# Reordering the last batch's normalisation and quantisation in the FFN tail, and separate PSUM banks for the last down projections

A Trainium2 kernel in raw Bass, reviewed for correctness before it was run.

## The reference

~~~python
import numpy as np
import jax
import jax.numpy as jnp
def _softmax(x, axis=-1):
    return jax.nn.softmax(x, axis=axis)
def _gelu(x):
    return jax.nn.gelu(x, approximate=True)
def _silu(x):
    return jax.nn.silu(x)
def _sigmoid(x):
    return jax.nn.sigmoid(x)
def _layernorm(x, axis=-1, eps=1e-05):
    m = jnp.mean(x, axis=axis, keepdims=True)
    v = jnp.var(x, axis=axis, keepdims=True)
    return (x - m) / jnp.sqrt(v + eps)
def _scatter_add(tgt, idx, src, axis=0):
    return tgt.at[idx].add(src)
def _segment_sum(src, seg, n):
    return jax.ops.segment_sum(src, seg, n)
kernel_name = 'mk_seq_preln_d1_jaxref_r8_87dfdf'
def setup_inputs(seed: int=0):
    np.random.seed(seed)
    _w = jnp.asarray
    def _L0_attn_setup():
        import jax, jax.numpy as jnp
        import numpy as np
        B, N, D = (4, 256, 128)
        H, HD = (16, 64)
        MAX_SEQ = 512
        INNER = H * HD
        def _rope_tables(n, head_dim):
            inv_freq = 1.0 / 10000.0 ** (jnp.arange(0, head_dim, 2, dtype=jnp.float32) / head_dim)
            pos = jnp.arange(n, dtype=jnp.float32)
            ang = pos[:, None] * inv_freq[None, :]
            return (jnp.sin(ang), jnp.cos(ang))
        key = jax.random.key(seed)
        ks = jax.random.split(key, 5)
        s = 0.02
        return {'x': jax.random.normal(ks[0], (B, N, D), dtype=jnp.float32), 'ln_gamma': jnp.ones((D,), jnp.float32), 'ln_beta': jnp.zeros((D,), jnp.float32), 'w_qkv': jax.random.normal(ks[1], (D, 3 * INNER), dtype=jnp.float32) * s, 'w_out': jax.random.normal(ks[2], (INNER, D), dtype=jnp.float32) * s, 'b_out': jnp.zeros((D,), jnp.float32)}
    _L0_attn_in = _L0_attn_setup()
    def _L0_ffn_setup():
        import jax, jax.numpy as jnp
        import numpy as np
        BLOCK = 16
        _GRID = jnp.array([0.0, 0.5, 1.0, 1.5, 2.0, 3.0, 4.0, 6.0], dtype=jnp.float32)
        _MID = jnp.array([0.25, 0.75, 1.25, 1.75, 2.5, 3.5, 5.0], dtype=jnp.float32)
        def fp4_quant_dequant(x):
            shape = x.shape
            xb = x.reshape(shape[:-1] + (shape[-1] // BLOCK, BLOCK))
            scale = jnp.max(jnp.abs(xb), axis=-1, keepdims=True) / 6.0
            scale = jnp.maximum(scale, jnp.float32(1e-12))
            xn = xb / scale
            idx = jnp.searchsorted(_MID, jnp.abs(xn))
            q = _GRID[idx] * jnp.sign(xn) * scale
            return q.reshape(shape)
        def fp4_linear(x, w):
            xq = fp4_quant_dequant(x)
            wq = fp4_quant_dequant(w)
            return jnp.einsum('bsk,nk->bsn', xq, wq)
        key = jax.random.key(seed)
        k1, k2, k3, k4 = jax.random.split(key, 4)
        H, I = (128, 352)
        x = jax.random.normal(k1, (4, 512, H), dtype=jnp.float32)
        w_gate = jax.random.normal(k2, (I, H), dtype=jnp.float32) * 0.02
        w_up = jax.random.normal(k3, (I, H), dtype=jnp.float32) * 0.02
        w_down = jax.random.normal(k4, (H, I), dtype=jnp.float32) * 0.02
        return {'x': x, 'w_gate': w_gate, 'w_up': w_up, 'w_down': w_down}
    _L0_ffn_in = _L0_ffn_setup()
    _d = {'L0_attn_x': _L0_attn_in['x'], 'L0_attn_ln_gamma': _L0_attn_in['ln_gamma'], 'L0_attn_ln_beta': _L0_attn_in['ln_beta'], 'L0_attn_w_qkv': _L0_attn_in['w_qkv'], 'L0_attn_w_out': _L0_attn_in['w_out'], 'L0_attn_b_out': _L0_attn_in['b_out'], 'L0_ffn_w_gate': _L0_ffn_in['w_gate'], 'L0_ffn_w_up': _L0_ffn_in['w_up'], 'L0_ffn_w_down': _L0_ffn_in['w_down']}
    _x0 = _d['L0_attn_x']
    _d['L0_attn_x'] = jax.random.normal(jax.random.fold_in(jax.random.key(seed), 1), (4, 1024, 128), dtype=_x0.dtype)
    del _x0
    return _d
def reference(L0_attn_x, L0_attn_ln_gamma, L0_attn_ln_beta, L0_attn_w_qkv, L0_attn_w_out, L0_attn_b_out, L0_ffn_w_gate, L0_ffn_w_up, L0_ffn_w_down):
    def _L0_attn_ref(x, ln_gamma, ln_beta, w_qkv, w_out, b_out):
        import jax, jax.numpy as jnp
        import numpy as np
        B, N, D = (4, 256, 128)
        H, HD = (16, 64)
        MAX_SEQ = 512
        INNER = H * HD
        def _rope_tables(n, head_dim):
            inv_freq = 1.0 / 10000.0 ** (jnp.arange(0, head_dim, 2, dtype=jnp.float32) / head_dim)
            pos = jnp.arange(n, dtype=jnp.float32)
            ang = pos[:, None] * inv_freq[None, :]
            return (jnp.sin(ang), jnp.cos(ang))
        b, n, d = x.shape
        mu = jnp.mean(x, axis=-1, keepdims=True)
        var = jnp.var(x, axis=-1, keepdims=True)
        xn = (x - mu) / jnp.sqrt(var + 1e-05) * ln_gamma + ln_beta
        qkv = xn @ w_qkv
        q, k, v = jnp.split(qkv, 3, axis=-1)
        def to_heads(t):
            return t.reshape(b, n, H, HD).transpose(0, 2, 1, 3)
        q, k, v = (to_heads(q), to_heads(k), to_heads(v))
        sin, cos = _rope_tables(n, HD)
        sin = sin[None, None]
        cos = cos[None, None]
        half = HD // 2
        def rotate(t):
            t1, t2 = (t[..., :half], t[..., half:])
            return jnp.concatenate([t1 * cos - t2 * sin, t2 * cos + t1 * sin], axis=-1)
        qr, kr = (rotate(q), rotate(k))
        scale = HD ** (-0.5)
        scores = jnp.einsum('bhid,bhjd->bhij', qr, kr) * scale
        probs = jax.nn.softmax(scores, axis=-1)
        out = jnp.einsum('bhij,bhjd->bhid', probs, v)
        out = out.transpose(0, 2, 1, 3).reshape(b, n, INNER)
        return out @ w_out + b_out
    def _L0_ffn_ref(x, w_gate, w_up, w_down):
        import jax, jax.numpy as jnp
        import numpy as np
        BLOCK = 16
        _GRID = jnp.array([0.0, 0.5, 1.0, 1.5, 2.0, 3.0, 4.0, 6.0], dtype=jnp.float32)
        _MID = jnp.array([0.25, 0.75, 1.25, 1.75, 2.5, 3.5, 5.0], dtype=jnp.float32)
        def fp4_quant_dequant(x):
            shape = x.shape
            xb = x.reshape(shape[:-1] + (shape[-1] // BLOCK, BLOCK))
            scale = jnp.max(jnp.abs(xb), axis=-1, keepdims=True) / 6.0
            scale = jnp.maximum(scale, jnp.float32(1e-12))
            xn = xb / scale
            idx = jnp.searchsorted(_MID, jnp.abs(xn))
            q = _GRID[idx] * jnp.sign(xn) * scale
            return q.reshape(shape)
        def fp4_linear(x, w):
            xq = fp4_quant_dequant(x)
            wq = fp4_quant_dequant(w)
            return jnp.einsum('bsk,nk->bsn', xq, wq)
        gate = fp4_linear(x, w_gate)
        y = fp4_linear(x, w_up)
        h = jax.nn.silu(gate) * y
        return fp4_linear(h, w_down)
    x = L0_attn_x
    x = x + _L0_attn_ref(_layernorm(x, axis=-1), L0_attn_ln_gamma, L0_attn_ln_beta, L0_attn_w_qkv, L0_attn_w_out, L0_attn_b_out)
    x = x + _L0_ffn_ref(_layernorm(x, axis=-1), L0_ffn_w_gate, L0_ffn_w_up, L0_ffn_w_down)
    return x
_drawn_inputs = setup_inputs
def setup_inputs(seed=0):
    import zlib
    import numpy as np
    out = dict(_drawn_inputs(seed))
    spreads = {'L0_attn_ln_gamma': (1.0, 0.6),
     'L0_attn_ln_beta': (0.0, 0.473),
     'L0_attn_b_out': (0.0, 0.1)}
    factors = {'L0_attn_w_qkv': 3.289,
     'L0_attn_w_out': 3.333,
     'L0_ffn_w_gate': 5.669,
     'L0_ffn_w_up': 5.512,
     'L0_ffn_w_down': 5.537}
    for name, (base, spread) in spreads.items():
        noise = np.random.default_rng([zlib.crc32(name.encode()), seed]).standard_normal(out[name].shape)
        drawn = base * np.exp(spread * noise) if base else spread * noise
        out[name] = jnp.asarray(drawn.astype(out[name].dtype))
    for name, factor in factors.items():
        out[name] = (out[name] * factor).astype(out[name].dtype)
    return out
~~~

## The kernel before

This version passed the check below.

Parts that the change does not touch are left out, as marked.

~~~python
import itertools
from contextlib import ExitStack
import numpy as np
import concourse.bass as bass
from concourse import mybir
F32 = mybir.dt.float32
F32R = mybir.dt.float32r
I32 = mybir.dt.int32
ALU = mybir.AluOpType
ACT = mybir.ActivationFunctionType
AX = mybir.AxisListType
PART = 128
BATCH, TOKENS, D = 4, 1024, 128
HEADS, HD = 16, 64
INNER = HEADS * HD
FFN = 352
BLOCK = 16
EPS = 1e-5
SCALE = HD ** -0.5
TILES = BATCH * TOKENS // PART
TPB = TOKENS // PART
PPB = HEADS // 2
PAIRS = BATCH * PPB
JT = TOKENS // PART
CH = 512
RING = 8
STEPS = 2 * JT
HALF = TPB // 2
SETS = 3
FIRST_KEYS = 2
QUARTER = CH // 2
KSL = [(0, 128), (128, 128), (256, FFN - 256)]
GT = 4
GROUPS = TILES // GT
ROUND_C = 1.5 * 2.0 ** 22
TIES_DOWN = 1.0 - 2.0 ** -22
EXPONENT = 0x7F800000
RSQRT_SEED = 0x5F3759DF
def wait(engine, semaphore, value):
    if value > 0:
        engine.wait_ge(semaphore, value)
def each(scale, blocks):
    return scale[:, 0:blocks].unsqueeze(2).broadcast_to([PART, blocks, BLOCK])
def block_program(nc, ctx, x_d, gamma_d, beta_d, wqkv_d, wout_d, bout_d, wg_d, wu_d, wd_d,
                  cos_d, sin_d, ident_d, sums_d, recips_d, out_d):
    def sb(name, shape, dt=F32):
        return ctx.enter_context(nc.sbuf_tensor(name, shape, dt))
    def sem(name):
        return ctx.enter_context(nc.semaphore(name))
# ... lines 50 to 85 left out
    qrecip = sb("qrecip", [PART, 96])
    qscale = sb("qscale", [PART, 96])
    wgT = sb("wgT", [PART, FFN])
    wuT = sb("wuT", [PART, FFN])
    wdT = sb("wdT", [PART, 3, D])
    flat = "p a n -> p (a n)"
    probs_flat = probs[:, :].rearrange("p r a n -> p (r a n)")
    ln_stats = ln_columns[:, 0:6 * TILES].rearrange("p (t s) -> p t s", s=6)
    ln_mean, ln_var, ln_tmp0, ln_tmp1, ln_tmp2, ln_rstd, ln_shift = (
        ln_columns[:, (6 + i) * TILES:(7 + i) * TILES] for i in range(7))
    W_COLS = 6 * D + FFN
    w_raw, w_quant = probs_flat[:, 0:2 * TOKENS], probs_flat[:, 2 * TOKENS:4 * TOKENS]
    w_work = psum_keys[:, :].rearrange("p c a n -> p (c a n)")
    yT = xnT
    y_val = [xnT[:, g * CH:(g + 1) * CH] for g in range(GROUPS)]
    tanh_all = probs_flat[:, 0:GT * FFN]
    h_all = [probs_flat[:, (1 + r) * GT * FFN:(2 + r) * GT * FFN] for r in range(3)]
    hT = probs_flat[:, 4 * GT * FFN:4 * GT * FFN + GT * 3 * PART]
    h_exp = [t[:, :].rearrange("p c a n -> p (c a n)")[:, 0:GT * FFN] for t in (psum_keys, first_sum)]
    st = [ctx.enter_context(nc.psum_tensor(f"st{i}", [PART, 2, CH], F32)) for i in range(2)]
    mx = ctx.enter_context(nc.psum_tensor("mx", [PART, 2, CH], F32))
    ms = ctx.enter_context(nc.psum_tensor("ms", [PART, CH], F32))
    po = ctx.enter_context(nc.psum_tensor("po", [PART, CH], F32))
    halves = [st[0][:, c] for c in range(2)]
    gate_up, hT_banks = [mx, st[1]], [ms, halves[1]]
    h_amax, h_recip = (halves[0][:, i * PART:i * PART + GT * FFN // BLOCK] for i in range(2))
    ln_in, tables_in, bout_in = sem("ln_in"), sem("tables_in"), sem("bout_in")
    x_in, ffw_in = [sem(f"x{b}_in") for b in range(BATCH)], sem("ffw_in")
    step = sem("step")
    const_done, one_rows_done = sem("const_done"), sem("one_rows_done")
    bias_added = sem("bias_added")
    xn_done, xnT_ps, xnT_done = sem("xn_done"), sem("xnT_ps"), sem("xnT_done")
    wq_done, wT_ps, wT_done = sem("wq_done"), sem("wT_ps"), sem("wT_done")
    pair_in, wout_in = [sem("even_pair_in"), sem("odd_pair_in")], sem("wout_in")
    mx_full, mx_free, ms_full, ms_free = (sem(n) for n in ("mx_full", "mx_free", "ms_full", "ms_free"))
    po_copied = sem("po_copied")
    cos_done, swap_in = sem("cos_done"), [sem("swap_k_in"), sem("swap_q_in")]
    rotated, hi_done, lo_done = sem("rotated"), sem("hi_done"), sem("lo_done")
    mask_done, key_part = sem("mask_done"), sem("key_part")
    maxcol_done = sem("maxcol_done")
    st_ps, exp_done, pv_ps, key_sum = sem("st_ps"), sem("exp_done"), sem("pv_ps"), sem("key_sum")
    recip_done, norm_done = sem("recip_done"), sem("norm_done")
    sums_out, sums_in, recips_out, recips_in = (sem(n) for n in ("sums_out", "sums_in", "recips_out", "recips_in"))
    stats_done, roots_begun, seeds_done, rstd_done = (sem(n) for n in ("stats_done", "roots_begun", "seeds_done",
                                                                       "rstd_done"))
    y_normalised, y_max_done, y_scale_done = sem("y_normalised"), sem("y_max_done"), sem("y_scale_done")
    y_recip_done, y_scaled, y_exp_done = sem("y_recip_done"), sem("y_scaled"), sem("y_exp_done")
    w_val_done, y_val_done, yq_done = sem("w_val_done"), sem("y_val_done"), sem("yq_done")
    h_own_done = sem("h_own_done")
# ... lines 135 to 137 left out
    UNITS = (
# ... lines 139 to 145 left out
    FIRST, LAST_P = -2, PAIRS
# ... lines 147 to 160 left out
    def read_out(engine, unit):
        engine.wait_ge(ms_free, order_of[unit] + 1)
    def keys_added(P, c):
        return (JT - FIRST_KEYS - 1) * (2 * P + c)
    ATTENTION_ROWS = slice(TPB, TILES)
    def batch_rows(b):
        return slice(b * TPB, (b + 1) * TPB)
    def over_pairs(pair, after={}):
        for P in range(FIRST, LAST_P + 1):
            pair(P)
            if P in after:
                after[P]()
    def over_groups(group, after={}):
        for g in range(GROUPS):
            group(g, g % 2)
# ... lines 176 to 181 left out
    def _(sp):
# ... lines 183 to 188 left out
        sp.dma_start(beta[:, :], beta_d.rearrange("(d a) -> d a", a=1)).then_inc(ln_in, 16)
        wait(sp, const_done, 1)
        for m, w in enumerate((wg_d, wu_d)):
            for c, (k0, kn) in enumerate(KSL):
                sp.dma_start(w_raw[0:kn, (3 * m + c) * D:(3 * m + c + 1) * D],
                             w[k0:k0 + kn, :]).then_inc(ffw_in, 16)
        sp.dma_start(w_raw[:, 6 * D:6 * D + FFN], wd_d).then_inc(ffw_in, 16)
        def load_pair(X):
# ... lines 197 to 219 left out
        def return_reciprocals(F, c):
# ... lines 221 to 223 left out
            sp.wait_ge(recips_out, 16 * n + 16)
            wait(sp, norm_done, n - 1)
            for a in range(2):
                sp.dma_start(rsum[HD * a:HD * a + HD, bass.ts(c, CH)],
                             recips_d[c, a * CH:(a + 1) * CH].partition_broadcast(HD)).then_inc(recips_in, 16)
        def pair(P):
            F, L = P - 1, P + 2
# ... lines 231 to 258 left out
    def _(pool):
# ... lines 260 to 295 left out
        def y_scales(g):
            pool.wait_ge(y_max_done, g + 1)
            nc.gpsimd.tensor_scalar(y_scale[:, g % 2], y_amax[:, g % 2], 1.0 / 6.0, 1e-12, ALU.mult, ALU.max)\
              .then_inc(y_scale_done, 1)
        def scale_y(g):
            pool.wait_ge(y_recip_done, g + 1)
            link(nc.gpsimd.tensor_scalar(y_recip[:, g % 2], y_recip[:, g % 2], TIES_DOWN, None, ALU.mult))
            y = y_val[g].rearrange("p (b k) -> p b k", k=BLOCK)
            nc.gpsimd.tensor_tensor(y, y, each(y_recip[:, g % 2], CH // BLOCK), ALU.mult).then_inc(y_scaled, 1)
        def round_y(g):
            pool.wait_ge(y_val_done, g + 1)
            round_and_scale(y_val[g], y_exp[:, :], y_scale[:, g % 2], CH // BLOCK).then_inc(yq_done, 1)
# ... lines 308 to 310 left out
        def variance(rows, statistics, root):
# ... lines 312 to 321 left out
            link(nc.gpsimd.tensor_tensor(var, var, tmp0, ALU.add))
            nc.gpsimd.tensor_scalar(tmp0, var, EPS, None, ALU.add).then_inc(roots_begun, 1)
            pool.wait_ge(roots_begun, root)
        def newton(y, rows, root):
# ... lines 326 to 332 left out
        def twice(rows, root):
# ... lines 334 to 336 left out
            link(nc.gpsimd.tensor_tensor(tmp0, tmp1, ln_var[:, rows], ALU.mult))
            nc.gpsimd.tensor_scalar(tmp0, tmp0, EPS, None, ALU.add).then_inc(roots_begun, 1)
            pool.wait_ge(roots_begun, root)
        def shift(rows):
# ... lines 341 to 381 left out
        def rope_add(L, s):
            pool.wait_ge(cos_done, 4 * L + 2 * s + 2)
            pool.wait_ge(swap_in[s], 64 * L + 64)
            nc.gpsimd.tensor_tensor(raw[s], raw[s], swp[s], ALU.add).then_inc(rotated, 1)
        def rope_lo(L, s):
            pool.wait_ge(hi_done, 2 * L + s + 1)
            nc.gpsimd.tensor_tensor(heads[:, L % SETS, s, 1], raw[s], heads[:, L % SETS, s, 0].bitcast(F32), ALU.subtract)\
              .then_inc(lo_done, 1)
        def pair(P):
            F, N, L = P - 1, P + 1, P + 2
            b = (P + 1) // PPB
            for i in range(STEPS):
                if i == 0 and b < BATCH and P == max(PPB * b - 1, 0):
                    add_bias(b)
                if i == 1 and present(N):
                    rope_lo(N, 1)
                if present(P):
                    attention_norm(P, i)
                    ffn_norm(P, i)
                if i == 2 and present(F):
                    normalise(F, 0)
                if i == 7 and present(L):
                    rope_add(L, 0)
                if i == 9 and present(F):
                    normalise(F, 1)
                if i == 11 and present(L):
                    rope_add(L, 1)
                if i == 12 and present(L):
                    rope_lo(L, 0)
                if present(P):
                    add_step(P, i)
        round_weights()
        over_pairs(pair)
        def group(g, q):
            if g < GROUPS - 1:
                round_h(g, q)
        def last_variance():
            variance(batch_rows(BATCH - 1), 2 * TILES, BATCH + 2)
        def last_roots():
            newton(ln_rstd[:, batch_rows(BATCH - 1)], batch_rows(BATCH - 1), BATCH + 2)
            shift(batch_rows(BATCH - 1))
        def last_scales():
            y_scales(GROUPS - 2)
            y_scales(GROUPS - 1)
        def last_scaled():
            scale_y(GROUPS - 2)
            scale_y(GROUPS - 1)
            round_y(GROUPS - 2)
        over_groups(group, {0: last_variance, 1: last_roots, 2: last_scales, 3: last_scaled, 4: lambda: round_y(GROUPS - 1)})
    @block.scalar
    def _(act):
        act.wait_ge(ln_in, 48)
        for c in range(2):
            act.wait_ge(xnT_ps, c + 1)
            nc.scalar.activation(xnT[:, bass.ts(c, CH)], halves[c], ACT.Identity, bias=beta[:, 0:1],
                                 scale=gamma[:, 0:1]).then_inc(xnT_done, 1)
        def ffn_weights():
            for m, wT in enumerate((wgT, wuT)):
                act.wait_ge(wT_ps, m + 1)
                nc.scalar.activation(wT[:, :], st[1][:, m, 0:FFN], ACT.Copy).then_inc(wT_done, 1)
            act.wait_ge(wT_ps, 3)
            nc.scalar.activation(wdT[:, 0:2, :].rearrange("p c d -> p (c d)"), halves[0][:, 0:2 * D], ACT.Copy)\
              .then_inc(wT_done, 1)
            kn = KSL[2][1]
            nc.scalar.activation(wdT[0:kn, 2, :], halves[0][0:kn, 2 * D:3 * D], ACT.Copy).then_inc(wT_done, 1)
        def normalise_x(b, c):
            act.wait_ge(rstd_done, 1)
            if b > 1:
                filled(act, ("X", b - 1, 1))
            else:
                act.wait_ge(xnT_ps, 2)
            for t in range(HALF * c, HALF * c + HALF):
                j = b * TPB + t
                nc.scalar.activation(xn[:, t, :], resid[:, j, :], ACT.Identity, bias=ln_shift[:, j:j + 1],
                                     scale=ln_rstd[:, j:j + 1]).then_inc(xn_done, 1)
        def normalise_y(g):
            b = g // 2
            act.wait_ge(rstd_done, b + 2)
            filled(act, ("V", PPB * b + PPB - 1, 1))
            for t in range(GT):
                j = g * GT + t
                nc.scalar.activation(y_val[g][:, t * D:(t + 1) * D], resid[:, j, :], ACT.Identity,
                                     bias=ln_shift[:, j:j + 1], scale=ln_rstd[:, j:j + 1]).then_inc(y_normalised, 1)
        def x_evac(b, c):
            filled(act, ("X", b, c))
            nc.scalar.activation(xnT[:, b * TOKENS + c * CH:b * TOKENS + (c + 1) * CH], ms[:, :], ACT.Identity,
                                 bias=beta[:, 0:1], scale=gamma[:, 0:1]).then_inc(ms_free, 1)
        def y_evac(g):
            filled(act, ("Y", g, 0))
            nc.scalar.activation(yT[:, g * CH:(g + 1) * CH], ms[:, :], ACT.Copy).then_inc(ms_free, 1)
        def exp(P, i):
            step_n = STEPS * P + i
            act.wait_ge(st_ps, step_n + 1)
            if step_n >= RING:
                act.wait_ge(pv_ps, step_n - RING + 1)
                old, c, jt = (step_n - RING) // STEPS, ((step_n - RING) // JT) % 2, (step_n - RING) % JT
                if jt < FIRST_KEYS:
                    act.wait_ge(key_part, 2 * (2 * old + c) + 2)
                else:
                    act.wait_ge(key_sum, keys_added(old, c) + max(jt - FIRST_KEYS, 1))
            nc.scalar.activation(probs[:, step_n % RING], st[step_n % 2][:, :], ACT.Exp, scale=SCALE)\
              .then_inc(exp_done, 1)
        def v_evac(N, u):
            filled(act, ("V", N, u))
            wait(act, pv_ps, STEPS * (N - 1))
            nc.scalar.activation(v[:, N % 2, HALF * u:HALF * u + HALF].rearrange("p t d -> p (t d)"), ms[:, :], ACT.Copy)\
              .then_inc(ms_free, 1)
        def sum_copy(F, c):
            filled(act, ("S", F, c))
            wait(act, sums_out, 16 * (2 * F + c - 1))
            nc.scalar.activation(sums[:, c, :], ms[:, 0:QUARTER], ACT.Copy).then_inc(ms_free, 1)
        def po_copy(F, c):
            act.wait_ge(pv_ps, STEPS * F + JT * c + JT)
            if F > 1:
                filled(act, ("O", F - 2, c))
            nc.scalar.activation(oT[:, F % 2, bass.ts(c, CH)], po[:, :], ACT.Copy).then_inc(po_copied, 1)
        def hi(L, s):
            act.wait_ge(rotated, 2 * L + s + 1)
            wait(act, st_ps, STEPS * (L - SETS + 1))
            nc.scalar.activation(heads[:, L % SETS, s, 0], raw[s], ACT.Copy).then_inc(hi_done, 1)
        def pair(P):
            F, L = P - 1, P + 2
            for d in range(JT):
# ... lines 505 to 516 left out
                if (P, d) == (LAST_P, 0):
                    act.wait_ge(pv_ps, STEPS * PAIRS - JT + FIRST_KEYS)
                    act.wait_ge(key_part, 4 * PAIRS)
                    gate_tanh(0, (0,))
                if d == 0 and present(F):
# ... lines 522 to 527 left out
                    if kind == "X":
                        x_evac(X, u)
                    if kind == "Y":
                        y_evac(X)
                if P % PPB == 5 and P < PAIRS - PPB and d in (0, 2):
                    normalise_x(P // PPB + 1, d // 2)
                if P % PPB == 3 and PPB < P < PAIRS and d in (1, 2):
                    normalise_y(2 * (P // PPB - 1) + d - 1)
        def gate_tanh(g, tiles):
            for t in tiles:
                n = GT * g + t
                wait(act, gu_ps, n + 1)
                nc.scalar.activation(tanh_all[:, t * FFN:(t + 1) * FFN], gate_up[n % 2][:, 0, 0:FFN], ACT.Tanh,
                                     scale=0.5).then_inc(tanh_done, 1)
        def copy_hT(g):
            kn = KSL[2][1]
            for t in range(GT):
                wait(act, hT_ps, GT * g + t + 1)
                at = t * 3 * PART
                nc.scalar.activation(hT[:, at:at + 2 * PART], hT_banks[t % 2][:, 0:2 * PART], ACT.Copy)
                nc.scalar.activation(hT[0:kn, at + 2 * PART:at + 3 * PART], hT_banks[t % 2][0:kn, 2 * PART:3 * PART],
                                     ACT.Copy).then_inc(hT_done, 1)
        def group(g, q):
            gate_tanh(g, (2, 3))
            if g < GROUPS - 1:
                gate_tanh(g + 1, (0, 1))
            if g > 1:
                copy_hT(g - 2)
        def last_normalised():
            normalise_y(GROUPS - 2)
            normalise_y(GROUPS - 1)
        over_pairs(pair)
        act.wait_ge(key_sum, keys_added(PAIRS, 0))
        act.wait_ge(pv_ps, STEPS * PAIRS)
        gate_tanh(0, (1,))
        over_groups(group, {2: last_normalised, 4: lambda: y_evac(GROUPS - 2), 5: lambda: y_evac(GROUPS - 1)})
        copy_hT(GROUPS - 2)
        copy_hT(GROUPS - 1)
    @block.vector
    def _(dve):
        chain = [0]
        def link(ins):
            ins.then_inc(step, 1)
            chain[0] += 1
            dve.wait_ge(step, chain[0])
        def rsqrt(y, t, a):
            link(nc.vector.tensor_scalar(y.bitcast(I32), t.bitcast(I32), 1, None, ALU.logical_shift_right))
            link(nc.vector.tensor_scalar(y.bitcast(I32), y.bitcast(I32), -1.0, float(RSQRT_SEED),
                                         ALU.mult, ALU.add))
            for _ in range(3):
                link(nc.vector.scalar_tensor_tensor(a, y, -0.5, y, ALU.mult, ALU.mult))
                link(nc.vector.tensor_tensor(a, a, t, ALU.mult))
                link(nc.vector.scalar_tensor_tensor(y, a, 1.5, y, ALU.add, ALU.mult))
        def half_statistics(b, half):
            for t in range(b * TPB + HALF * half, b * TPB + HALF * half + HALF):
                nc.vector.bn_stats(ln_stats[:, t, :], resid[:, t, :]).then_inc(stats_done, 1)
        def tile_statistics(b):
            for half in range(2):
                half_statistics(b, half)
        def columns(b):
# ... lines 588 to 638 left out
        dve.wait_ge(ln_in, 48)
        nc.vector.tensor_tensor(mask[:, :], ident[:, 0:HALF], ident[:, HD:HD + HALF], ALU.add).then_inc(mask_done, 1)
        dve.wait_ge(mask_done, 1)
        def quantise_weights():
# ... lines 643 to 657 left out
        def spread_maxima(N, c):
            filled(dve, ("B", N, c))
            if N > 0:
                dve.wait_ge(st_ps, STEPS * (N - 1) + JT * (c + 1))
            tiles = [PART, HALF, PART]
            nc.vector.tensor_tensor(max_rows[:, bass.ts(c, CH)].rearrange("p (t q) -> p t q", t=HALF),
                                    ms[:, 0:PART].unsqueeze(1).broadcast_to(tiles),
                                    mask[:, :].unsqueeze(2).broadcast_to(tiles), ALU.mult).then_inc(ms_free, 1)
        def first_keys(P, c, a):
            dve.wait_ge(exp_done, STEPS * P + JT * c + FIRST_KEYS)
            if P > 0 and a == 0:
                filled(dve, ("S", P - 1, c))
            nc.vector.tensor_reduce(first_sum[:, c, a], probs[:, 0:FIRST_KEYS, a].rearrange("p r n -> p n r"), AX.X,
                                    ALU.add).then_inc(key_part, 1)
        def rope_parts(L, u):
            s, part = u // 2, bass.ts(u % 2, CH)
            if L == 0 and u == 0:
                dve.wait_ge(tables_in, 32)
            filled(dve, ("K", L, u))
            wait(dve, lo_done, 2 * (L - 1) + s + 1)
            wait(dve, swap_in[s], 64 * L)
            nc.vector.tensor_tensor(raw[s][:, part], ms[:, :], cos[:, part], ALU.mult).then_inc(cos_done, 1)
            nc.vector.tensor_tensor(sin_part[:, s, part], ms[:, :], sin[:, part], ALU.mult).then_inc(ms_free, 1)
        def reciprocals(F, c):
            dve.wait_ge(sums_in, 16 * (2 * F + c) + 16)
            nc.vector.reciprocal(spread[:, c, :], spread[:, c, :]).then_inc(recip_done, 1)
        def accumulate(F, u):
# ... lines 685 to 690 left out
            t = resid[:, first:first + HALF, :].rearrange("p t d -> p (t d)")
            nc.vector.tensor_tensor(t, ms[:, :], t, ALU.add).then_inc(ms_free, 1)
        def pair(P):
            F = P - 1
# ... lines 695 to 726 left out
        def finished_batch(P, d):
# ... lines 728 to 737 left out
            for g in (2 * b, 2 * b + 1):
# ... lines 739 to 744 left out
                if (P % PPB, d) == (4 + g % 2, 7):
                    constants_y(g)
        def seed_shift(y, rows, root):
            dve.wait_ge(roots_begun, root)
            y, t = y[:, rows].bitcast(I32), ln_tmp0[:, rows].bitcast(I32)
            link(nc.vector.tensor_scalar(y, t, 1, None, ALU.logical_shift_right))
        def seed(y, rows):
            y = y[:, rows].bitcast(I32)
            nc.vector.tensor_scalar(y, y, -1.0, float(RSQRT_SEED), ALU.mult, ALU.add).then_inc(seeds_done, 1)
        def maxima_y(g):
            dve.wait_ge(y_normalised, GT * (g + 1))
            if g >= 2:
                dve.wait_ge(y_scale_done, g - 1)
            nc.vector.tensor_reduce(y_amax[:, g % 2], blocked(y_val[g]), AX.X, ALU.max, apply_absolute_value=True)\
              .then_inc(y_max_done, 1)
        def reciprocals_y(g):
            dve.wait_ge(y_scale_done, g + 1)
            if g >= 2:
                dve.wait_ge(y_scaled, g - 1)
            nc.vector.reciprocal(y_recip[:, g % 2], y_scale[:, g % 2]).then_inc(y_recip_done, 1)
        def exponents_y(g):
            dve.wait_ge(y_scaled, g + 1)
            wait(dve, yq_done, g)
            exponents(y_val[g], y_exp[:, :]).then_inc(y_exp_done, 1)
        def constants_y(g):
            dve.wait_ge(y_exp_done, g + 1)
            rounding_constants(y_exp[:, :]).then_inc(y_val_done, 1)
        quantise_weights()
        over_pairs(pair)
        dve.wait_ge(pv_ps, STEPS * PAIRS - JT + FIRST_KEYS)
        dve.wait_ge(key_part, 4 * PAIRS)
        def gated(g, q):
            wait(dve, hT_ps, GT * (g - 2))
            for t in range(GT):
                e, h = tanh_all[:, t * FFN:(t + 1) * FFN], h_all[g % 3][:, t * FFN:(t + 1) * FFN]
                gate, up = (gate_up[t % 2][:, half] for half in range(2))
                if t == 2 and g > 2:
                    add_residual(g - 3)
                if g == 0 and t == 1:
                    dve.wait_ge(key_sum, keys_added(PAIRS, 0))
                    dve.wait_ge(pv_ps, STEPS * PAIRS)
                wait(dve, tanh_done, GT * g + t + 1)
                link(nc.vector.scalar_tensor_tensor(h, e, 1.0, gate[:, 0:FFN], ALU.add, ALU.mult))
                nc.vector.scalar_tensor_tensor(h, h, 0.5, up[:, 0:FFN], ALU.mult, ALU.mult).then_inc(h_done, 1)
            if g < 2:
                accumulate(PAIRS - 1, g)
                read_out(dve, ("O", PAIRS - 1, g))
                half_statistics(BATCH - 1, g)
            if g == 0:
                reciprocals(PAIRS - 1, 1)
                filled(dve, ("S", PAIRS - 1, 1))
            if g == 2:
                seed_shift(ln_rstd, batch_rows(BATCH - 1), BATCH + 2)
                seed(ln_rstd, batch_rows(BATCH - 1))
            if g in (3, 4):
                for last in range(GROUPS - 2, GROUPS):
                    (maxima_y, reciprocals_y)[g - 3](last)
            wait(dve, h_done, GT * g + GT)
            if g > 1:
                dve.wait_ge(hq_done, g - 1)
            block_scales(h_all[g % 3], h_scale[:, q], GT * FFN // BLOCK, h_amax, h_recip)
            link(scaled(h_all[g % 3], h_all[g % 3], GT * FFN // BLOCK, h_recip))
            link(exponents(h_all[g % 3], h_exp[q]))
            if g < GROUPS - 1:
                rounding_constants(h_exp[q]).then_inc(h_val_done, 1)
            else:
                link(rounding_constants(h_exp[q]))
                round_and_scale(h_all[g % 3], h_exp[q], h_scale[:, q], GT * FFN // BLOCK).then_inc(h_own_done, 1)
            if g in (4, 5):
                exponents_y(GROUPS + g - 6)
                constants_y(GROUPS + g - 6)
        def add_residual(g):
            wait(dve, down_ps, g + 1)
            t = resid[:, g * GT:(g + 1) * GT, :]
            nc.vector.tensor_tensor(t, po.rearrange("p (t d) -> p t d", t=GT), t, ALU.add)\
              .then_inc(y_done, 1)
        over_groups(gated)
        for g in range(GROUPS - 3, GROUPS):
            add_residual(g)
    @block.tensor
    def _(pe):
        mm = nc.tensor.matmul
        pe.wait_ge(ln_in, 48)
        pe.wait_ge(const_done, 1)
        pe.wait_ge(one_rows_done, 2)
        for c in range(2):
            pe.wait_ge(xn_done, HALF * c + HALF)
            for t in range(HALF):
                last = nc.tensor.transpose(halves[c][:, bass.ts(t, PART)], xn[:, HALF * c + t, :], ident[:, :])
            last.then_inc(xnT_ps, 1)
        def ffn_weights():
            pe.wait_ge(wq_done, 1)
            pe.wait_ge(xnT_done, 2)
            for m in range(2):
                for c, (k0, kn) in enumerate(KSL):
                    last = nc.tensor.transpose(st[1][:, m, k0:k0 + kn], w_quant[0:kn, (3 * m + c) * D:(3 * m + c + 1) * D],
                                               ident[0:kn, 0:kn])
                last.then_inc(wT_ps, 1)
            for c, (k0, kn) in enumerate(KSL):
                last = nc.tensor.transpose(halves[0][0:kn, c * D:(c + 1) * D], w_quant[:, 6 * D + k0:6 * D + k0 + kn],
                                           ident[:, :])
            last.then_inc(wT_ps, 1)
        def bank(unit):
            wait(pe, ms_free, order_of[unit])
        def scores(P, i):
            c, jt, step_n = i // JT, i % JT, STEPS * P + i
# ... lines 851 to 854 left out
            if jt == 0:
                read_out(pe, ("B", P, c))
            wait(pe, exp_done, step_n - 1)
            (k_hi, k_lo), (q_hi, q_lo) = ([heads[:, P % SETS, s, part] for part in range(2)] for s in range(2))
            keys, queries = bass.ts(jt, PART), bass.ts(c, CH)
            terms = ((k_lo[:, keys], q_hi[:, queries]), (k_hi[:, keys], q_hi[:, queries]),
                     (k_hi[:, keys], q_lo[:, queries]), (one_rows[:, :], max_rows[:, queries]))
            for n, (stationary, moving) in enumerate(terms):
                for a in range(2):
                    rows = slice(HD * a, HD * a + HD)
                    last = mm(st[step_n % 2][:, a], stationary[rows], moving[rows], start=(n == 0), stop=(n == 3))
            last.then_inc(st_ps, 1)
        def times_v(step_n):
            P, i = step_n // STEPS, step_n % STEPS
# ... lines 869 to 872 left out
            if jt == 0:
                wait(pe, po_copied, 2 * P + c)
            for a in range(2):
                last = mm(po[HD * a:HD * a + HD, :], v[:, P % 2, jt, HD * a:HD * a + HD],
                          probs[:, step_n % RING, a], start=(jt == 0), stop=(jt == JT - 1))
            last.then_inc(pv_ps, 1)
        def batch(X):
            return xnT[:, (X // PPB) * TOKENS:(X // PPB + 1) * TOKENS]
        def project_v(N, u):
            bank(("V", N, u))
            pe.wait_ge(pair_in[N % 2], 16 * (N // 2 + 1))
            for t in range(HALF):
                last = mm(ms[:, bass.ts(t, PART)], batch(N)[:, bass.ts(HALF * u + t, PART)], wqkv[:, N % 2, 2, :],
                          start=True, stop=True)
            last.then_inc(ms_full, 1)
        def project_kq(L, u):
            s, c = u // 2, u % 2
# ... lines 890 to 897 left out
        def max_scores(N, u):
            t, half = u // 2, u % 2
            banks = mx
            if N == 0 and u < 12:
                banks = (mx, st[0], st[1])[u % 3]
                wait(pe, mx_free, u - 2)
                if u == 1:
                    pe.wait_ge(wT_done, 4)
            else:
                wait(pe, mx_free, 16 * N + u)
            if u == 0:
                pe.wait_ge(hi_done, 2 * N + 2)
            for a in range(2):
                rows = slice(HD * a, HD * a + HD)
                last = mm(banks[:, a, :], heads[rows, N % SETS, 1, 0, bass.ts(t, PART)],
                          heads[rows, N % SETS, 0, 0, bass.ts(half, CH)], start=True, stop=True)
            last.then_inc(mx_full, 1)
        def max_transpose(N, c):
            bank(("B", N, c))
            pe.wait_ge(maxcol_done, 2 * N + c + 1)
            nc.tensor.transpose(ms[:, 0:PART], maxcol[:, c, :], ident[:, :]).then_inc(ms_full, 1)
        def softmax_sums(F, c):
            bank(("S", F, c))
            pe.wait_ge(key_part, 2 * (2 * F + c) + 2)
            pe.wait_ge(key_sum, keys_added(F, c + 1))
            for part in (first_sum, psum_keys):
                for j in range(4):
                    a, quarter = j // 2, bass.ts(j % 2, QUARTER)
                    last = mm(ms[32 * j:32 * j + 32, 0:QUARTER], ones[:, 0:32], part[:, c, a, quarter],
                              start=part is first_sum, stop=part is psum_keys)
            last.then_inc(ms_full, 1)
        def output_projection(F, u):
            bank(("O", F, u))
            pe.wait_ge(norm_done, 2 * F + u + 1)
            pe.wait_ge(wout_in, 16 * (F + 1))
            for t in range(HALF):
                last = mm(ms[:, bass.ts(t, D)], oT[:, F % 2, bass.ts(HALF * u + t, PART)], wout[:, :],
                          start=True, stop=True)
            last.then_inc(ms_full, 1)
        def pair(P):
            for d in range(JT):
                N, u = maxima_at(P, d, 0)
# ... lines 940 to 954 left out
                if (P, d) == (LAST_P, 0):
                    pe.wait_ge(mx_free, 16 * PAIRS)
                    gate_and_up(0, (0,))
                for n in (STEPS * P + 2 * d - 2, STEPS * P + 2 * d - 1):
# ... lines 959 to 969 left out
        def transpose_xn(b, c):
            bank(("X", b, c))
            pe.wait_ge(xn_done, TPB * b + HALF * c + HALF)
            for t in range(HALF):
                last = nc.tensor.transpose(ms[:, bass.ts(t, PART)], xn[:, HALF * c + t, :], ident[:, :])
            last.then_inc(ms_full, 1)
        def transpose_y(g):
            bank(("Y", g, 0))
            pe.wait_ge(yq_done, g + 1)
            for t in range(GT):
                last = nc.tensor.transpose(ms[:, bass.ts(t, PART)], y_val[g][:, bass.ts(t, D)], ident[:, :])
            last.then_inc(ms_full, 1)
        def gate_and_up(g, tiles):
            read_out(pe, ("Y", g, 0))
            for t in tiles:
                n = GT * g + t
                wait(pe, h_done, n - 1)
                banks = gate_up[n % 2]
                for half, wT in ((0, wgT), (1, wuT)):
                    last = mm(banks[:, half, 0:FFN], yT[:, g * CH + t * PART:g * CH + (t + 1) * PART], wT[:, :],
                              start=True, stop=True)
                last.then_inc(gu_ps, 1)
        def transpose_h(g, t):
            wait(pe, hT_done, GT * g + t - 1)
            for c, (k0, kn) in enumerate(KSL):
                last = nc.tensor.transpose(hT_banks[t % 2][0:kn, c * PART:(c + 1) * PART],
                                           h_all[g % 3][:, t * FFN + k0:t * FFN + k0 + kn], ident[:, :])
            last.then_inc(hT_ps, 1)
        def down(g):
            if g == GROUPS - 1:
                pe.wait_ge(h_own_done, 1)
            else:
                wait(pe, hq_done, g + 1)
            wait(pe, y_done, g)
            transpose_h(g, 0)
            for t in range(GT):
                if t + 1 < GT:
                    transpose_h(g, t + 1)
                wait(pe, hT_done, GT * g + t + 1)
                for c, (k0, kn) in enumerate(KSL):
                    at = (3 * t + c) * PART
                    last = mm(po[:, t * D:(t + 1) * D], hT[0:kn, at:at + PART], wdT[0:kn, c, :],
                              start=(c == 0), stop=(c == 2))
            last.then_inc(down_ps, 1)
        def last_y(g):
            transpose_y(g)
            read_out(pe, ("Y", g, 0))
        def group(g, q):
            gate_and_up(g, (2, 3))
            if g < 2:
                output_projection(PAIRS - 1, g)
            if g == 1:
                read_out(pe, ("O", PAIRS - 1, 1))
            if g < GROUPS - 1:
                gate_and_up(g + 1, (0, 1))
            if g > 1:
                down(g - 2)
        over_pairs(pair, {-2: ffn_weights})
        pe.wait_ge(exp_done, STEPS * PAIRS)
        pe.wait_ge(po_copied, 2 * PAIRS)
        gate_and_up(0, (1,))
        over_groups(group, {4: lambda: last_y(GROUPS - 2), 5: lambda: last_y(GROUPS - 1)})
        down(GROUPS - 2)
        down(GROUPS - 1)
_INS = ['L0_attn_x', 'L0_attn_ln_gamma', 'L0_attn_ln_beta', 'L0_attn_w_qkv', 'L0_attn_w_out',
        'L0_attn_b_out', 'L0_ffn_w_gate', 'L0_ffn_w_up', 'L0_ffn_w_down']
# ... lines 1036 to 1040 left out
def kernel(**inputs):
# ... lines 1042 to 1047 left out
    for name in _INS:
        a = _np.ascontiguousarray(inputs[name])
        arrays[f"in_{name}_dram"] = a
        args.append(nc.dram_tensor(f"in_{name}_dram", a.shape, _mybir.dt.from_np(a.dtype), kind="ExternalInput").ap())
    cos, sin = rope_tables()
    for name, a in (("cos", cos), ("sin", sin), ("ident", _np.eye(PART, dtype=_np.float32))):
        arrays[f"in_{name}_dram"] = _np.ascontiguousarray(a)
        args.append(nc.dram_tensor(f"in_{name}_dram", a.shape, _mybir.dt.float32, kind="ExternalInput").ap())
    for name in ("sums", "recips"):
        args.append(nc.dram_tensor(name, (2, TOKENS), _mybir.dt.float32, kind="Internal").ap())
    out = nc.dram_tensor("out_0_dram", (TILES, PART, D), _mybir.dt.float32, kind="ExternalOutput").ap()
# ... lines 1059 to 1063 left out
~~~

## The change

The change shortens the FFN tail. The last batch's roots, scales and rounding each move one group earlier on Pool and VectorE, and its normalisation moves earlier within group 2 on ScalarE, so its `yT` columns are ready sooner. The down projections of the last two groups get their own banks, the two halves of `mx` once the gate and up results there have been read. TensorE then no longer waits for the residual add before starting them.

~~~diff
--- before.py
+++ after.py
@@ -106,9 +106,9 @@
     mx = ctx.enter_context(nc.psum_tensor("mx", [PART, 2, CH], F32))
     ms = ctx.enter_context(nc.psum_tensor("ms", [PART, CH], F32))
     po = ctx.enter_context(nc.psum_tensor("po", [PART, CH], F32))
     halves = [st[0][:, c] for c in range(2)]
-    gate_up, hT_banks = [mx, st[1]], [ms, halves[1]]
+    gate_up, hT_banks, down_banks = [mx, st[1]], [ms, halves[1]], [po, mx[:, 0], mx[:, 1]]
     h_amax, h_recip = (halves[0][:, i * PART:i * PART + GT * FFN // BLOCK] for i in range(2))
     ln_in, tables_in, bout_in = sem("ln_in"), sem("tables_in"), sem("bout_in")
     x_in, ffw_in = [sem(f"x{b}_in") for b in range(BATCH)], sem("ffw_in")
     step = sem("step")
@@ -414,21 +414,20 @@
         over_pairs(pair)
         def group(g, q):
             if g < GROUPS - 1:
                 round_h(g, q)
-        def last_variance():
+        def last_roots():
             variance(batch_rows(BATCH - 1), 2 * TILES, BATCH + 2)
-        def last_roots():
             newton(ln_rstd[:, batch_rows(BATCH - 1)], batch_rows(BATCH - 1), BATCH + 2)
             shift(batch_rows(BATCH - 1))
         def last_scales():
-            y_scales(GROUPS - 2)
-            y_scales(GROUPS - 1)
+            for g in (GROUPS - 2, GROUPS - 1):
+                y_scales(g)
         def last_scaled():
-            scale_y(GROUPS - 2)
-            scale_y(GROUPS - 1)
+            for g in (GROUPS - 2, GROUPS - 1):
+                scale_y(g)
             round_y(GROUPS - 2)
-        over_groups(group, {0: last_variance, 1: last_roots, 2: last_scales, 3: last_scaled, 4: lambda: round_y(GROUPS - 1)})
+        over_groups(group, {0: last_roots, 1: last_scales, 2: last_scaled, 3: lambda: round_y(GROUPS - 1)})
     @block.scalar
     def _(act):
         act.wait_ge(ln_in, 48)
         for c in range(2):
@@ -548,20 +547,16 @@
                 nc.scalar.activation(hT[0:kn, at + 2 * PART:at + 3 * PART], hT_banks[t % 2][0:kn, 2 * PART:3 * PART],
                                      ACT.Copy).then_inc(hT_done, 1)
         def group(g, q):
             gate_tanh(g, (2, 3))
+            if g == 2:
+                normalise_y(GROUPS - 2)
+                normalise_y(GROUPS - 1)
             if g < GROUPS - 1:
                 gate_tanh(g + 1, (0, 1))
             if g > 1:
                 copy_hT(g - 2)
-        def last_normalised():
-            normalise_y(GROUPS - 2)
-            normalise_y(GROUPS - 1)
-        over_pairs(pair)
-        act.wait_ge(key_sum, keys_added(PAIRS, 0))
-        act.wait_ge(pv_ps, STEPS * PAIRS)
-        gate_tanh(0, (1,))
-        over_groups(group, {2: last_normalised, 4: lambda: y_evac(GROUPS - 2), 5: lambda: y_evac(GROUPS - 1)})
+        over_groups(group, {4: lambda: y_evac(GROUPS - 2), 5: lambda: y_evac(GROUPS - 1)})
         copy_hT(GROUPS - 2)
         copy_hT(GROUPS - 1)
     @block.vector
     def _(dve):
@@ -792,14 +787,15 @@
                 half_statistics(BATCH - 1, g)
             if g == 0:
                 reciprocals(PAIRS - 1, 1)
                 filled(dve, ("S", PAIRS - 1, 1))
-            if g == 2:
-                seed_shift(ln_rstd, batch_rows(BATCH - 1), BATCH + 2)
-                seed(ln_rstd, batch_rows(BATCH - 1))
-            if g in (3, 4):
-                for last in range(GROUPS - 2, GROUPS):
-                    (maxima_y, reciprocals_y)[g - 3](last)
+            if g in (2, 3):
+                for last in (GROUPS - 2, GROUPS - 1):
+                    (maxima_y, reciprocals_y)[g - 2](last)
+            if g == 4:
+                last_exponents(GROUPS - 1)
+            if g == GROUPS - 1:
+                add_residual(g - 2)
             wait(dve, h_done, GT * g + GT)
             if g > 1:
                 dve.wait_ge(hq_done, g - 1)
             block_scales(h_all[g % 3], h_scale[:, q], GT * FFN // BLOCK, h_amax, h_recip)
@@ -809,18 +805,23 @@
                 rounding_constants(h_exp[q]).then_inc(h_val_done, 1)
             else:
                 link(rounding_constants(h_exp[q]))
                 round_and_scale(h_all[g % 3], h_exp[q], h_scale[:, q], GT * FFN // BLOCK).then_inc(h_own_done, 1)
-            if g in (4, 5):
-                exponents_y(GROUPS + g - 6)
-                constants_y(GROUPS + g - 6)
+            if g == 1:
+                seed_shift(ln_rstd, batch_rows(BATCH - 1), BATCH + 2)
+                seed(ln_rstd, batch_rows(BATCH - 1))
+            if g == 3:
+                last_exponents(GROUPS - 2)
+        def last_exponents(g):
+            exponents_y(g)
+            constants_y(g)
         def add_residual(g):
             wait(dve, down_ps, g + 1)
             t = resid[:, g * GT:(g + 1) * GT, :]
-            nc.vector.tensor_tensor(t, po.rearrange("p (t d) -> p t d", t=GT), t, ALU.add)\
+            nc.vector.tensor_tensor(t, down_banks[max(0, g - GROUPS + 3)].rearrange("p (t d) -> p t d", t=GT), t, ALU.add)\
               .then_inc(y_done, 1)
         over_groups(gated)
-        for g in range(GROUPS - 3, GROUPS):
+        for g in range(GROUPS - 2, GROUPS):
             add_residual(g)
     @block.tensor
     def _(pe):
         mm = nc.tensor.matmul
@@ -999,17 +1000,20 @@
             if g == GROUPS - 1:
                 pe.wait_ge(h_own_done, 1)
             else:
                 wait(pe, hq_done, g + 1)
-            wait(pe, y_done, g)
+            if g < GROUPS - 2:
+                wait(pe, y_done, g)
+            else:
+                pe.wait_ge(h_done, GT * GROUPS - 1)
             transpose_h(g, 0)
             for t in range(GT):
                 if t + 1 < GT:
                     transpose_h(g, t + 1)
                 wait(pe, hT_done, GT * g + t + 1)
                 for c, (k0, kn) in enumerate(KSL):
                     at = (3 * t + c) * PART
-                    last = mm(po[:, t * D:(t + 1) * D], hT[0:kn, at:at + PART], wdT[0:kn, c, :],
+                    last = mm(down_banks[max(0, g - GROUPS + 3)][:, t * D:(t + 1) * D], hT[0:kn, at:at + PART], wdT[0:kn, c, :],
                               start=(c == 0), stop=(c == 2))
             last.then_inc(down_ps, 1)
         def last_y(g):
             transpose_y(g)
~~~

## The check

The check is the build for the chip, then a run in the instruction-level simulator with its race detector on. The run must end, and the outputs must be finite and agree with the reference within bounds. The ways it can end:

A. it passes
B. a data race: two accesses to the same memory (SBUF, PSUM or DRAM) that nothing orders, a PSUM bank conflict among them
C. a semaphore race: a wait that different increments can meet, or an increment or clear that is not ordered with a wait and can change what the wait sees
D. deadlock or hang: instructions wait on each other for ever, whether the build finds the cycle, the simulator stops, or the run times out
E. NaN or inf turns up in an output or on the way
F. wrong values: finite, but they differ from the reference by more than the check allows
G. a read of memory that was never written or still holds another tile's data, or an access out of bounds
H. the build refuses the kernel: no space, an operand or instruction that the hardware rules do not allow, or a check of the builder such as low-precision accumulation
I. the chip stops the program with an error

## The review, before the run

**ScalarE program (least trust).** The hunk replaces six statements between `group` and the final `copy_hT` calls with one `over_groups(...)`. Moving `last_normalised` into `group` accounts for only part of that. The removed lines also include `over_pairs(pair)`, the waits on `key_sum` and `pv_ps`, and `gate_tanh(0, (1,))`. The hunk header (20 old lines, 16 new) agrees with this reading. No other line shown calls ScalarE's `pair`. The shared helper `over_groups` is unchanged, and the other three compute engines keep their own `over_pairs`.

After the change ScalarE evacuates two `xnT` halves and goes straight to `group(0, 0)`. Its first instruction there is `gate_tanh(0, (2, 3))`. With n = 2 this is `wait(act, gu_ps, n + 1)`, that is `gu_ps >= 3`.

`gu_ps` is raised only in TensorE's `gate_and_up`. Its first call is at `(P, d) == (LAST_P, 0)`, and tiles 2 and 3 of group 0 come after `pe.wait_ge(exp_done, STEPS * PAIRS)` = 512. TensorE must first pass `max_scores(0, 0)`, which has `pe.wait_ge(hi_done, 2 * N + 2)` = 2. For u = 1 it also needs `wT_done` at 4.

`hi_done` comes only from ScalarE's `hi`, a step of the pair pipeline; `exp_done` comes only from `exp`. `wT_done` comes from ScalarE's `ffn_weights`, whose call is not shown but can only sit in that pipeline. None is emitted now. At the latest, TensorE stops at `hi_done` while ScalarE waits on `gu_ps`. `ms_free` increments from `v_evac` and `x_evac` are missing too. VectorE and Pool then stall on `ms_full`, `exp_done` or `hi_done`. The cycle is closed.

Even if that wait passed, `tanh_done` would end at 30 instead of 32, since tiles 0 and 1 of group 0 lost their tanh.

**Down banks.** `down_banks[max(0, g - GROUPS + 3)]` gives `po` for g ≤ 5, `mx[:, 0]` for 6 and `mx[:, 1]` for 7. Even tiles use `mx`, the last being n = 30. `pe.wait_ge(h_done, GT * GROUPS - 1)` = 31 covers VectorE's read of it, and that follows ScalarE's tanh through `tanh_done`. Safe.

For g = 5, `wait(pe, y_done, g)` still protects `po`. `add_residual(5)` now runs in `gated(7)` after its four tiles, and needs `down_ps >= 6`. TensorE's `group(7)` issues `down(5)` with no need of anything later in `gated(7)`. The final loop covers 6 and 7, so every group is added once.

**Last batch on Pool and VectorE.** `last_roots` follows `round_h(0)`. Its statistics come from `gated(0)` and `gated(1)`, and its seed from the end of `gated(1)`. `gated(2)` needs `hq_done >= 1`, already given by `round_h(0)`. No cycle.

`maxima_y` in `gated(2)` needs `y_normalised` 28 and 32, from ScalarE's `group(2)`. `y_scales` follows `round_h(1)`. `reciprocals_y` in `gated(3)` needs `y_scale_done` 7 and 8. `scale_y` follows `round_h(2)`.

`last_exponents(6)` ends `gated(3)`. `last_exponents(7)` in `gated(4)` waits for `yq_done` 7, so the single `y_exp` is not overwritten early. `round_y(7)` follows `round_h(3)`, which needs only `gated(3)`. These orders are consistent.

**Build, shapes and numerics.** `last_exponents` and `add_residual` are defined before `over_groups(gated)` runs. Slices of `mx` are [128, 512] F32, one bank each, the shape of `po`. No arithmetic changes. Nothing new runs before the stall that could race or read unwritten memory.

Chances: A 2%, B 1%, C 1%, D 93%, E 0.5%, F 0.5%, G 1%, H 1%, I 0%.

Forecast: D

## The result

The version deadlocked.

~~~text
DeadlockException: Deadlock detected!
simulate(): machine quiescent with 17 timeline(s) still parked — deadlock:
  core 0 I-1223: parked on SemWait { wait: SyncWait { sync_type: semaphore, id: 130, ant_name: Some("hi_done"), wait_mode: sem_ge_imm, wait_value: Some(1), wait_reg: None }, receive_overhead_ns: 35 }
  core 0 I-1225: parked on DeviceAcquire { device: Engine { engine: Pool, component: WAIT_STAGE }, role: OTHER, parts: DeviceParts { mask: 65535, mode: 0 } }
  core 0 I-1227: parked on DeviceAcquire { device: Engine { engine: Pool, component: WAIT_STAGE }, role: OTHER, parts: DeviceParts { mask: 65535, mode: 0 } }
  core 0 I-3112: parked on SemWait { wait: SyncWait { sync_type: semaphore, id: 159, ant_name: Some("gu_ps"), wait_mode: sem_ge_imm, wait_value: Some(3), wait_reg: None }, receive_overhead_ns: 8 }
  core 0 I-3114: parked on DeviceAcquire { device: Engine { engine: Activation, component: WAIT_STAGE }, role: OTHER, parts: DeviceParts { mask: 65535, mode: 0 } }
  core 0 I-3116: parked on DeviceAcquire { device: Engine { engine: Activation, component: WAIT_STAGE }, role: OTHER, parts: DeviceParts { mask: 65535, mode: 0 } }
  core 0 I-3118: parked on DeviceAcquire { device: Engine { engine: Activation, component: WAIT_STAGE }, role: OTHER, parts: DeviceParts { mask: 65535, mode: 0 } }
  core 0 I-3120: parked on DeviceAcquire { device: Engine { engine: Activation, component: WAIT_STAGE }, role: OTHER, parts: DeviceParts { mask: 65535, mode: 0 } }
  core 0 I-3122: parked on DeviceAcquire { device: Engine { engine: Activation, component: WAIT_STAGE }, role: OTHER, parts: DeviceParts { mask: 65535, mode: 0 } }
  core 0 I-3124: parked on DeviceAcquire { device: Engine { engine: Activation, component: WAIT_STAGE }, role: OTHER, parts: DeviceParts { mask: 65535, mode: 0 } }
  core 0 I-3126: parked on DeviceAcquire { device: Engine { engine: Activation, component: WAIT_STAGE }, role: OTHER, parts: DeviceParts { mask: 65535, mode: 0 } }
  core 0 I-3128: parked on DeviceAcquire { device: Engine { engine: Activation, component: WAIT_STAGE }, role: OTHER, parts: DeviceParts { mask: 65535, mode: 0 } }
  core 0 I-3401: parked on SemWait { wait: SyncWait { sync_type: semaphore, id: 131, ant_name: Some("lo_done"), wait_mode: sem_ge_imm, wait_value: Some(1), wait_reg: None }, receive_overhead_ns: 11 }
  core 0 I-6503: parked on SemWait { wait: SyncWait { sync_type: semaphore, id: 124, ant_name: Some("ms_free"), wait_mode: sem_ge_imm, wait_value: Some(5), wait_reg: None }, receive_overhead_ns: 12 }
[cut]
~~~

## The repair

A later version passed the same check. Against the failing version:

~~~diff
--- before.py
+++ after.py
@@ -549,18 +549,22 @@
         def group(g, q):
             gate_tanh(g, (2, 3))
             if g == 2:
                 normalise_y(GROUPS - 2)
                 normalise_y(GROUPS - 1)
             if g < GROUPS - 1:
                 gate_tanh(g + 1, (0, 1))
             if g > 1:
                 copy_hT(g - 2)
+        over_pairs(pair)
+        act.wait_ge(key_sum, keys_added(PAIRS, 0))
+        act.wait_ge(pv_ps, STEPS * PAIRS)
+        gate_tanh(0, (1,))
         over_groups(group, {4: lambda: y_evac(GROUPS - 2), 5: lambda: y_evac(GROUPS - 1)})
         copy_hT(GROUPS - 2)
         copy_hT(GROUPS - 1)
     @block.vector
     def _(dve):
         chain = [0]
         def link(ins):
             ins.then_inc(step, 1)
             chain[0] += 1
~~~

## Why

**The fault.** The hunk that moves `normalise_y` into `group` on ScalarE deletes more than `last_normalised`. It also removes `over_pairs(pair)`, the waits on `key_sum` and `pv_ps`, and `gate_tanh(0, (1,))`. ScalarE's `pair` is still defined, but no printed line calls it. After the two `xnT` evacuations the program goes straight to `over_groups(group, ...)`, so ScalarE does no attention work.

**The order of events, engine by engine.**

- **ScalarE.** Its first instruction in the tail is `gate_tanh(0, (2, 3))`. For t = 2, n = 2, so `wait(act, gu_ps, n + 1)` asks for 3. This is the parked wait on `gu_ps` with value 3; the ids after it are parked on the Activation wait stage.
- **TensorE, the holder of `gu_ps`.** In code order the third increment comes from `gate_and_up(g, (2, 3))` in `group(0)`. That call stands after `over_pairs(pair, {-2: ffn_weights})` and after `pe.wait_ge(exp_done, STEPS * PAIRS)`, which is 512. TensorE must therefore get through its whole pair pipeline first.
- **Pool.** At P = -2, i = 12 it calls `rope_lo(0, 0)`, which waits for `hi_done` at 2·0 + 0 + 1 = 1. The log shows that value. The only printed increment is ScalarE's `hi(L, s)`, a step of the attention pipeline.
- **VectorE.** `rope_parts` waits for `lo_done` at 2(L - 1) + s + 1. A value of 1 means L = 1, s = 0. Pool's `rope_lo(0, 0)` would raise it.
- **`ms_free` at 5.** This fits TensorE's `bank`. VectorE released the four `("K", 0, u)` units, and the fifth release is the one for `("K", 1, 0)`, stuck behind `lo_done`. `UNITS` is left out and the log does not name this waiter's engine, so this link is an inference.

The cycle is: ScalarE waits for TensorE (`gu_ps`), TensorE for VectorE (`ms_free`), VectorE for Pool (`lo_done`), and Pool for ScalarE (`hi_done`).

**The repair.** It adds back exactly the four deleted lines, in their old place before `over_groups`.

- `over_pairs(pair)` restores `hi`, so `hi_done` reaches 1 and the chain above opens. It also restores `exp` and the evacuations of the pairs. It cures the printed deadlock; no wait was loosened to silence it.
- `gate_tanh(0, (1,))` is needed for the count. `gated(7, ...)` waits for `tanh_done` at 32 for its last tile, and without this line the total would be 31. A version with only `over_pairs(pair)` restored was not run.
- The waits on `key_sum` and `pv_ps` return with it. They keep the rest of the tail, which writes `tanh_all` and `hT` inside `probs`, behind the last readers of the probabilities; the ring slots of `tanh_all` are already covered by the two waits before `gate_tanh(0, (0,))` in `pair`. No run separates them from the other two lines.

**What has nothing to do with it.** The repair leaves untouched the `down_banks` change, the earlier `last_roots`, `last_scales` and `last_scaled`, `last_exponents`, the moved `normalise_y` calls and the new wait on `h_done`. All of them are in the version that passed.

**What stays open.** The log is cut after 14 of 17 parked timelines, so the remaining three are unknown.

## On a chip

Yes, it would hang there too. The missing increments belong to instructions that the program no longer contains, so the waits cannot be met on any machine; this rests on the code. The Trainium skill's page "Debugging Trainium Hangs" lists unsatisfiable semaphore waits as a cause of kernel hangs, and by that page an execute that outlives its timeout ends in `NRT_TIMEOUT` or status 1204; no chip run is shown.

## The review in hindsight

The review was right. The deciding step was to read the removed lines one by one against the stated move: "Moving `last_normalised` into `group` accounts for only part of that." It then checked that nothing else called ScalarE's `pair`, and computed the first blocked wait, `gu_ps >= 3`, which the log shows exactly.

Two details of the chain can be made more exact. The review gave `hi_done` at 2 in `max_scores(0, 0)` as TensorE's latest stop, a bound that holds, and named the `ms_free` increments of `v_evac` and `x_evac` as missing, which they are. The log's `ms_free` wait at 5 points to an earlier stop, where the missing release is VectorE's own, from `rope_parts`. For VectorE and Pool together it listed `ms_full`, `exp_done` or `hi_done`; `hi_done` is right for Pool, but the log also shows a wait on `lo_done`, which the list lacks and which fits VectorE. The line `wait(dve, lo_done, 2 * (L - 1) + s + 1)` gives that at L = 1. Neither detail alters the cause or the letter.

## What to carry to other kernels

When a change moves code inside one engine's program, account for every removed line: each must reappear elsewhere or be shown to be dead. In a kernel with one instruction stream per engine, check after the edit that each engine still calls its main loop, because a function that is defined but never called builds without complaint. Then take the first wait that follows the cut in the shortened stream and follow its increments to the engine that raises them; if that engine must first pass a wait that only the removed part could have met, the kernel hangs.
